# A change to a kernel

A Trainium2 kernel in raw Bass. Each change is traced through the code before it is run; then its result is given, and at the end why.

## The inputs

From the reference program:

~~~python
kernel_name = 'mk_cond_seq_d2_seqx_r8_4ff1f2'
~~~

The reference program's inputs, by name, type and shape:

~~~text
x: float32 [4, 256, 128]
itok_B_6_14: int32 [4]
condB_theta: float32 [4]
condB_phi: float32 [4]
L0_cond_ln_g: float32 [128]
L0_cond_ln_b: float32 [128]
L0_cond_subj_emb: float32 [32, 64]
L0_cond_hyp_w1: float32 [64, 128]
L0_cond_hyp_b1: float32 [128]
L0_cond_hyp_w2: float32 [128, 128]
L0_cond_hyp_b2: float32 [128]
L0_cond_sty_w1: float32 [128, 64]
L0_cond_sty_b1: float32 [64]
L0_cond_sty_w2: float32 [64, 256]
L0_cond_sty_b2: float32 [256]
L0_cond_router_w: float32 [128, 8]
L0_cond_exp_w1: float32 [8, 128, 512]
L0_cond_exp_b1: float32 [8, 512]
L0_cond_exp_w2: float32 [8, 512, 128]
L0_cond_exp_b2: float32 [8, 128]
~~~

## The kernel

This version passes the check below.

~~~python
from contextlib import ExitStack
import concourse.bass as bass
from concourse import mybir
ALU = mybir.AluOpType
ACT = mybir.ActivationFunctionType
F32 = mybir.dt.float32
F32R = mybir.dt.float32r
I32 = mybir.dt.int32
U32 = mybir.dt.uint32
P = 128
B = 4
T = 256
D = 128
E = 8
FF = 512
C = FF // P
NT = B * T // P
HALF = 512
TH = HALF // P
N = B * T
SUBJECTS, SE, SH = 32, 64, 128
UNITS = 2 * C
PASS = 2 * UNITS
AHEAD = 3
GATE_AT = 2
GATES_AT = 8
WCOLS = FF + C * D
IDENT, PARTNER = 0, 128
(LN_G, LN_B, HYP_B1, HYP_B2, STY_B1, STY_BG, STY_BB) = range(256, 263)
ANGLE = 263
ROUTER = ANGLE + B
EXPERT_NO = ROUTER + E
EXP_B2 = EXPERT_NO + E
NPAR = EXP_B2 + E
HYP_W2, STY_W1, HYP_W1, STY_W2, SUBJ = 0, 128, 192, 320, 576
NSUB = 640
LN_EPS, TIME_EPS, GAMMA_EPS = 1e-5, 1e-8, 1e-8
TWO_PI_HI = 6.28125
TWO_PI_LO = 0.0019353071795864769
ROUND = 12582912.0
PI_BELOW = 3.1415925
HALF_PI = 1.5707963267948966
def moe_rotate(nc, x, itok, params, subnet, experts, biases, out):
    with ExitStack() as ctx:
        def sb(name, shape, dt=F32):
            return ctx.enter_context(nc.sbuf_tensor(name, shape, dt))
        def sem(name):
            return ctx.enter_context(nc.semaphore(name))
        par = sb("par", [P, NPAR])
        sub = sb("sub", [P, NSUB])
        itok_i = sb("itok_i", [SUBJECTS, B], I32)
        itok_f = sb("itok_f", [SUBJECTS, B])
        row_no = sb("row_no", [SUBJECTS, 1])
        onehot = sb("onehot", [SUBJECTS, B])
        consts = sb("consts", [P, 4])
        eps_ln, eps_time, one, half_pi = (consts[:, i:i + 1] for i in range(4))
        x_tok = sb("x_tok", [P, NT, D])
        z_tok = sb("z_tok", [P, NT, D])
        out_tok = sb("out_tok", [P, NT, D])
        tok_part = sb("tok_part", [P, NT, 6])
        tok_stat = sb("tok_stat", [P, NT, 2])
        tok_ln = sb("tok_ln", [P, NT])
        tok_guess = sb("tok_guess", [P, NT])
        tok_tmp = sb("tok_tmp", [P, 2, NT])
        tok_rstd = sb("tok_rstd", [P, NT])
        h = sb("h", [P, N])
        feat_part = sb("feat_part", [P, B, 6])
        feat_stat = sb("feat_stat", [P, B, 2])
        feat_ln = sb("feat_ln", [P, B])
        feat_guess = sb("feat_guess", [P, B])
        feat_tmp = sb("feat_tmp", [P, 5, B])
        feat_shift = sb("feat_shift", [P, B])
        feat_scale = sb("feat_scale", [P, B])
        scaled = sb("scaled", [P, N])
        x_hi = sb("x_hi", [P, N], F32R)
        x_lo = sb("x_lo", [P, N], F32R)
        emb = sb("emb", [SE, B])
        hyp1 = sb("hyp1", [SH, B])
        hyp = sb("hyp", [SH, B])
        sty1 = sb("sty1", [SH // 2, B])
        gamma_raw = sb("gamma_raw", [P, B])
        beta = sb("beta", [P, B])
        sp_abs = sb("sp_abs", [P, B])
        sp_exp = sb("sp_exp", [P, B])
        sp_ln = sb("sp_ln", [P, B])
        sp_one = sb("sp_one", [P, B])
        sp_err = sb("sp_err", [P, B])
        sp_log1p = sb("sp_log1p", [P, B])
        gamma = sb("gamma", [P, B])
        router_hi = sb("router_hi", [P, E], F32R)
        router_lo = sb("router_lo", [P, E], F32R)
        logit_rows = sb("logit_rows", [E, N])
        logits = sb("logits", [P, NT, E])
        top = sb("top", [P, NT, 8])
        top_at = sb("top_at", [P, NT, 8], U32)
        top_at_f = sb("top_at_f", [P, NT, 2])
        gap = sb("gap", [P, NT])
        gap_exp = sb("gap_exp", [P, NT])
        gap_sum = sb("gap_sum", [P, NT])
        gates = sb("gates", [P, NT, 2])
        picked = sb("picked", [P, 2, NT, E])
        combine = sb("combine", [P, E, NT])
        combine_rows = sb("combine_rows", [E * NT, P])
        w_raw = [sb(f"w_raw{i}", [P, WCOLS]) for i in range(2)]
        w_hi = [sb(f"w_hi{i}", [P, WCOLS], F32R) for i in range(2)]
        w_lo = [sb(f"w_lo{i}", [P, WCOLS], F32R) for i in range(2)]
        bias = [sb(f"bias{i}", [P, C]) for i in range(2)]
        gate_all = [sb(f"gate_all{i}", [P, N]) for i in range(2)]
        hid = [sb(f"hid{i}", [P, HALF]) for i in range(4)]
        hid_hi = [sb(f"hid_hi{i}", [P, HALF], F32R) for i in range(4)]
        hid_lo = [sb(f"hid_lo{i}", [P, HALF], F32R) for i in range(4)]
        gated = [sb(f"gated{i}", [P, HALF]) for i in range(2)]
        held_out = [sb(f"held_out{i}", [P, HALF]) for i in range(2)]
        acc = [sb(f"acc{i}", [P, HALF]) for i in range(2)]
        angle = sb("angle", [P, 4, B])
        sin_a = sb("sin_a", [P, B])
        cos_a = sb("cos_a", [P, B])
        rot_tmp = sb("rot_tmp", [P, 2, B, D])
        rotation = sb("rotation", [P, B, D])
        ps_hid = [ctx.enter_context(nc.psum_tensor(f"ps_hid{i}", [P, HALF], F32)) for i in range(4)]
        ps_out = [ctx.enter_context(nc.psum_tensor(f"ps_out{i}", [P, HALF], F32)) for i in range(2)]
        ps_aux = [ctx.enter_context(nc.psum_tensor(f"ps_aux{i}", [P, HALF], F32)) for i in range(2)]
        ps_final = [ps_aux, ps_hid[:2]]
        ps_z = [*ps_out, *ps_hid[2:]]
        gate_dram = nc.dram_tensor("gate_dram", [E, N], F32, kind="Internal").ap()
        x_in = [sem(f"x_in{n}") for n in range(2)]
        par_in, sub_in, itok_in = sem("par_in"), sem("sub_in"), sem("itok_in")
        w_in = [sem(f"w_in{i}") for i in range(2)]
        bias_in = [sem(f"bias_in{i}") for i in range(2)]
        gate_in = [sem(f"gate_in{i}") for i in range(2)]
        gate_out = sem("gate_out")
        out_done = sem("out_done")
        pool_step = sem("pool_step")
        onehot_done, consts_done, angle_done, rotation_done = (
            sem("onehot_done"), sem("consts_done"), sem("angle_done"), sem("rotation_done"))
        w_hi0_done, w_hi1_done, w_lo_first = sem("w_hi0_done"), sem("w_hi1_done"), sem("w_lo_first")
        z_done, top_done, acc_by_pool = sem("z_done"), sem("top_done"), sem("acc_by_pool")
        pe_raw, pe_z, pe_mlp = sem("pe_raw"), sem("pe_z"), sem("pe_mlp")
        pe_logit_rows, pe_logits, pe_gates, pe_final = (
            sem("pe_logit_rows"), sem("pe_logits"), sem("pe_gates"), sem("pe_final"))
        layer1_done, layer2_done = sem("layer1_done"), sem("layer2_done")
        raw_copied, mlp_copied = sem("raw_copied"), sem("mlp_copied")
        act_step = sem("act_step")
        tok_guessed, feat_guessed, h_done, x_hi_done = (
            sem("tok_guessed"), sem("feat_guessed"), sem("h_done"), sem("x_hi_done"))
        softplus_parts, gap_exp_done = sem("softplus_parts"), sem("gap_exp_done")
        logit_rows_copied, gates_copied = sem("logit_rows_copied"), sem("gates_copied")
        w_hi_done, w_lo_done = sem("w_hi_done"), sem("w_lo_done")
        last_gated, held_done = sem("last_gated"), sem("held_done")
        act_done, hi_done, lo_done = sem("act_done"), sem("hi_done"), sem("lo_done")
        trig_done, out_copied = sem("trig_done"), sem("out_copied")
        dve_step = sem("dve_step")
        styled = sem("styled")
        tok_stats, feat_stats, scaled_done, x_lo_done = (
            sem("tok_stats"), sem("feat_stats"), sem("scaled_done"), sem("x_lo_done"))
        router_done, logits_copied, gap_done, combine_done = (
            sem("router_done"), sem("logits_copied"), sem("gap_done"), sem("combine_done"))
        gates_done = sem("gates_done")
        gated_done, acc_done = sem("gated_done"), sem("acc_done")
        out_view = out.rearrange("b (p j) d -> b p (j d)", p=P)
        ident = par[:, IDENT:IDENT + P]
        def w1(w, c):
            return w[:, c * P:(c + 1) * P]
        def w2(w, c):
            return w[:, FF + c * D:FF + (c + 1) * D]
        def half(a, n):
            return a[:, n * HALF:(n + 1) * HALF]
        block = ctx.enter_context(nc.Block())
        @block.sync
        def _(sp):
            for n in range(2):
                nc.sync.dma_start(x_tok[:, n * TH:(n + 1) * TH, :].rearrange("p (b j) d -> p b (j d)", b=2),
                                  x[2 * n:2 * n + 2].rearrange("b (p j) d -> p b (j d)", p=P)).then_inc(x_in[n], 16)
            nc.sync.dma_start(w_raw[0][:], experts[0]).then_inc(w_in[0], 16)
            nc.sync.dma_start(bias[0][:], biases[0]).then_inc(bias_in[0], 16)
            nc.sync.dma_start(bias[1][:], biases[1]).then_inc(bias_in[1], 16)
            nc.sync.dma_start(w_raw[1][:], experts[1]).then_inc(w_in[1], 16)
            for e in (0, 1):
                sp.wait_ge(w_lo_first, e + 1)
                nc.sync.dma_start(w_raw[e][:], experts[e + 2]).then_inc(w_in[e], 16)
            sp.wait_ge(gates_copied, 1)
            nc.sync.dma_start(gate_dram.rearrange("e (t p) -> (e t) p", p=P), combine_rows[:]).then_inc(gate_out, 16)
            sp.wait_ge(gate_out, 16)
            for e in (0, 1):
                nc.sync.dma_start(gate_all[e][:], gate_dram[e:e + 1, :].partition_broadcast(P)).then_inc(gate_in[e], 16)
            def prefetch(i, s, weights=True):
                e = 2 * i + s
                sp.wait_ge(act_done, UNITS * e)
                nc.sync.dma_start(bias[1 - s][:], biases[bass.ds(e + 1, 1)].rearrange("e p c -> (e p) c")).then_inc(bias_in[1 - s], 16)
                sp.wait_ge(gated_done, 2 * e)
                nc.sync.dma_start(gate_all[1 - s][:], gate_dram[bass.ds(e + 1, 1), :].partition_broadcast(P)).then_inc(gate_in[1 - s], 16)
                if weights:
                    sp.wait_ge(w_lo_done, e - 1)
                    nc.sync.dma_start(w_raw[s][:], experts[bass.ds(e + 2, 1)].rearrange("e p c -> (e p) c")).then_inc(w_in[s], 16)
            prefetch(0, 1, weights=False)
            with sp.Fori(1, 3) as i:
                prefetch(i, 0)
                prefetch(i, 1)
            prefetch(3, 0, weights=False)
            for b in (0, 1):
                sp.wait_ge(out_copied, b + 1)
                nc.sync.dma_start(out_view[b], out_tok[:, 2 * b:2 * b + 2, :].rearrange("p j d -> p (j d)")).then_inc(out_done, 16)
            sp.wait_ge(out_copied, 3)
            nc.sync.dma_start(out_view[2], out_tok[:, 4:6, :].rearrange("p j d -> p (j d)")).then_inc(out_done, 16)
            sp.wait_ge(out_done, 16 * B)
        @block.gpsimd
        def _(pool):
            steps = [0]
            def link(ins):
                steps[0] += 1
                ins.then_inc(pool_step, 1)
                pool.wait_ge(pool_step, steps[0])
            nc.gpsimd.dma_start(itok_i[:], itok.rearrange("(o b) -> o b", o=1).partition_broadcast(SUBJECTS)).then_inc(itok_in, 16)
            nc.gpsimd.memset(eps_ln, LN_EPS)
            nc.gpsimd.memset(eps_time, TIME_EPS)
            nc.gpsimd.memset(one, 1.0)
            nc.gpsimd.memset(half_pi, HALF_PI).then_inc(consts_done, 1)
            link(nc.gpsimd.iota(row_no[:], [[0, 1]], base=0, channel_multiplier=1, allow_small_or_imprecise_dtypes=True))
            pool.wait_ge(itok_in, 16)
            link(nc.gpsimd.tensor_copy(itok_f[:], itok_i[:]))
            nc.gpsimd.tensor_scalar(onehot[:], itok_f[:], row_no[:, 0:1], None, ALU.is_equal).then_inc(onehot_done, 1)
            pool.wait_ge(w_hi0_done, 1)
            nc.gpsimd.tensor_tensor(w_lo[0][:], w_raw[0][:], w_hi[0][:].bitcast(F32), ALU.subtract).then_inc(w_lo_first, 1)
            pool.wait_ge(w_in[1], 16)
            nc.gpsimd.tensor_copy(w_hi[1][:], w_raw[1][:]).then_inc(w_hi1_done, 1)
            pool.wait_ge(w_hi1_done, 1)
            nc.gpsimd.tensor_tensor(w_lo[1][:], w_raw[1][:], w_hi[1][:].bitcast(F32), ALU.subtract).then_inc(w_lo_first, 1)
            pool.wait_ge(par_in, 16)
            a = par[:, ANGLE:ANGLE + B]
            link(nc.gpsimd.tensor_scalar(angle[:, 0, :], a, 0.15915494309189535, ROUND, ALU.mult, ALU.add))
            link(nc.gpsimd.tensor_scalar(angle[:, 0, :], angle[:, 0, :], ROUND, None, ALU.subtract))
            link(nc.gpsimd.tensor_scalar(angle[:, 1, :], angle[:, 0, :], TWO_PI_HI, None, ALU.mult))
            link(nc.gpsimd.tensor_scalar(angle[:, 2, :], angle[:, 0, :], TWO_PI_LO, None, ALU.mult))
            link(nc.gpsimd.tensor_tensor(angle[:, 3, :], a, angle[:, 1, :], ALU.subtract))
            link(nc.gpsimd.tensor_tensor(angle[:, 1, :], angle[:, 3, :], angle[:, 2, :], ALU.subtract))
            nc.gpsimd.tensor_scalar(angle[:, 0, :], angle[:, 1, :], PI_BELOW, -PI_BELOW, ALU.min, ALU.max).then_inc(angle_done, 1)
            pool.wait_ge(top_done, 1)
            pool.wait_ge(gates_done, 1)
            for j in range(2):
                ins = nc.gpsimd.tensor_tensor(picked[:, j], picked[:, j], gates[:, :, j:j + 1].to_broadcast([P, NT, E]), ALU.mult)
            link(ins)
            nc.gpsimd.tensor_tensor(combine[:].rearrange("p e t -> p t e"), picked[:, 0], picked[:, 1], ALU.add).then_inc(combine_done, 1)
            for n in range(2):
                pool.wait_ge(raw_copied, n + 1)
                pool.wait_ge(gated_done, n + 1)
                nc.gpsimd.tensor_tensor(acc[n][:], acc[n][:], gated[n][:], ALU.add).then_inc(acc_by_pool, 1)
            pool.wait_ge(trig_done, 1)
            for b in range(B):
                nc.gpsimd.tensor_scalar(rot_tmp[:, 0, b, :], ident, cos_a[:, b:b + 1], None, ALU.mult)
                link(nc.gpsimd.tensor_scalar(rot_tmp[:, 1, b, :], par[:, PARTNER:PARTNER + D], sin_a[:, b:b + 1], None, ALU.mult))
            nc.gpsimd.tensor_tensor(rotation[:], rot_tmp[:, 0], rot_tmp[:, 1], ALU.add).then_inc(rotation_done, 1)
        @block.scalar
        def _(act):
            nc.scalar.dma_start(sub[:], subnet).then_inc(sub_in, 16)
            nc.scalar.dma_start(par[:], params).then_inc(par_in, 16)
            nc.scalar.preload_act_table_set("natural_log_exp_and_others")
            steps = [0]
            def link(ins):
                steps[0] += 1
                ins.then_inc(act_step, 1)
                act.wait_ge(act_step, steps[0])
            def copy_x_features(n):
                act.wait_ge(pe_raw, n + 1)
                nc.scalar.copy(acc[n][:], ps_aux[n][:]).then_inc(raw_copied, 1)
            def guess(n, stat, eps, ln, first, width, ready, done):
                act.wait_ge(ready, n + 1)
                s = slice(n * width, (n + 1) * width)
                link(nc.scalar.activation(ln[:, s], stat[:, s, 1], ACT.Ln, bias=eps))
                nc.scalar.activation(first[:, s], ln[:, s], ACT.Exp, scale=-0.5).then_inc(done, 1)
            def mlp(k, dst, rows, func, col):
                act.wait_ge(pe_mlp, k + 1)
                src = ps_hid[k // 5][0:rows, 8 * k:8 * k + B]
                if col is None:
                    ins = nc.scalar.copy(dst[:], src)
                else:
                    ins = nc.scalar.activation(dst[:], src, func, bias=par[0:rows, col:col + 1])
                ins.then_inc(mlp_copied, 1)
            def affine(b):
                act.wait_ge(pe_z, b + 1)
                nc.scalar.activation(h[:, b * T:(b + 1) * T], ps_z[b][:, 0:T], ACT.Identity, bias=par[:, LN_B:LN_B + 1],
                                     scale=par[:, LN_G:LN_G + 1]).then_inc(h_done, 1)
            def high_x(b):
                act.wait_ge(styled, b // 2 + 1)
                s = slice(b * T, (b + 1) * T)
                nc.scalar.activation(x_hi[:, s], h[:, s], ACT.Identity, bias=feat_shift[:, b:b + 1],
                                     scale=feat_scale[:, b:b + 1]).then_inc(x_hi_done, 1)
            act.wait_ge(consts_done, 1)
            guess(0, tok_stat, eps_ln, tok_ln, tok_guess, TH, tok_stats, tok_guessed)
            act.wait_ge(par_in, 16)
            mlp(0, emb, SE, None, None)
            mlp(1, hyp1, SH, ACT.Relu, HYP_B1)
            mlp(2, hyp, SH, ACT.Identity, HYP_B2)
            guess(1, tok_stat, eps_ln, tok_ln, tok_guess, TH, tok_stats, tok_guessed)
            mlp(3, sty1, SH // 2, ACT.Relu, STY_B1)
            affine(0)
            mlp(4, gamma_raw, P, ACT.Identity, STY_BG)
            mlp(5, beta, P, ACT.Identity, STY_BB)
            affine(1)
            act.wait_ge(mlp_copied, 6)
            link(nc.scalar.activation(sp_abs[:], gamma_raw[:], ACT.Abs))
            link(nc.scalar.activation(sp_exp[:], sp_abs[:], ACT.Exp, scale=-1.0))
            nc.scalar.activation(sp_ln[:], sp_exp[:], ACT.Ln, bias=one).then_inc(softplus_parts, 1)
            guess(0, feat_stat, eps_time, feat_ln, feat_guess, 2, feat_stats, feat_guessed)
            affine(2)
            affine(3)
            high_x(0)
            high_x(1)
            guess(1, feat_stat, eps_time, feat_ln, feat_guess, 2, feat_stats, feat_guessed)
            copy_x_features(0)
            high_x(2)
            high_x(3)
            copy_x_features(1)
            def unit(i, k, first=False, split_next=True):
                s, q = k // UNITS, k % 4
                u = PASS * i + k
                if k % UNITS == 0:
                    act.wait_ge(bias_in[s], 16 * (i + 1))
                act.wait_ge(layer1_done, u + 1)
                b1 = bias[s][:, k % C:k % C + 1]
                if q != 3:
                    if not (first and k < 4):
                        act.wait_ge(layer2_done, u - 3)
                    nc.scalar.activation(hid_hi[q][:], ps_hid[q][:], ACT.Relu, bias=b1)
                if not (first and k < 4):
                    act.wait_ge(lo_done, u - 3)
                nc.scalar.activation(hid[q][:], ps_hid[q][:], ACT.Relu, bias=b1).then_inc(act_done, 1)
                if k % UNITS == 3 and split_next and not (first and s == 0):
                    n = 1 - s
                    act.wait_ge(w_in[n], 16 * (i + 1 + s))
                    act.wait_ge(layer2_done, PASS * i + s * UNITS)
                    nc.scalar.copy(w_hi[n][:], w_raw[n][:]).then_inc(w_hi_done, 1)
            for k in range(PASS):
                unit(0, k, first=True)
                if k < 2:
                    act.wait_ge(pe_logit_rows, k + 1)
                    nc.scalar.copy(half(logit_rows, k), ps_aux[k][0:E, :]).then_inc(logit_rows_copied, 1)
                if k in (7, 11):
                    n = k // 4 - 1
                    act.wait_ge(layer2_done, C * (n + 1))
                    nc.scalar.copy(held_out[n][:], ps_out[n][:]).then_inc(held_done, 1)
                if k == 4:
                    act.wait_ge(gap_done, 1)
                    nc.scalar.activation(gap_exp[:], gap[:], ACT.Exp).then_inc(gap_exp_done, 1)
                if k == GATES_AT:
                    act.wait_ge(pe_gates, 1)
                    nc.scalar.copy(combine_rows[:], ps_aux[1][0:E * NT, 0:P]).then_inc(gates_copied, 1)
                if k == 12:
                    act.wait_ge(angle_done, 1)
                    nc.scalar.activation(sin_a[:], angle[:, 0, :], ACT.Sin)
                    link(nc.scalar.activation(angle[:, 1, :], angle[:, 0, :], ACT.Abs))
                    nc.scalar.activation(cos_a[:], angle[:, 1, :], ACT.Sin, bias=half_pi, scale=-1.0).then_inc(trig_done, 1)
            with act.Fori(1, 3) as i:
                for k in range(PASS):
                    unit(i, k)
            for k in range(PASS):
                unit(3, k, split_next=k < UNITS)
            for b in range(B):
                act.wait_ge(pe_final, b + 1)
                nc.scalar.copy(out_tok[:, 2 * b:2 * b + 2, :].rearrange("p j d -> p (j d)"),
                               ps_final[b // 2][b % 2][:, 0:2 * D]).then_inc(out_copied, 1)
            act.wait_ge(out_copied, 4)
            nc.scalar.dma_start(out_view[3], out_tok[:, 6:8, :].rearrange("p j d -> p (j d)")).then_inc(out_done, 16)
        @block.vector
        def _(dve):
            steps = [0]
            def link(ins):
                steps[0] += 1
                ins.then_inc(dve_step, 1)
                dve.wait_ge(dve_step, steps[0])
            def token_stats(*tiles):
                ins = None
                for t in tiles:
                    ins = nc.vector.bn_stats(tok_part[:, t, :], x_tok[:, t, :])
                return ins
            def join_token_stats(n):
                for t in range(n * TH, (n + 1) * TH):
                    ins = nc.vector.bn_aggr(tok_stat[:, t, :], tok_part[:, t, :])
                ins.then_inc(tok_stats, 1)
            def refine(n, stat, eps, first, tmp, width, guessed):
                s = slice(n * width, (n + 1) * width)
                dve.wait_ge(guessed, n + 1)
                link(nc.vector.scalar_tensor_tensor(tmp[:, 0, s], stat[:, s, 1], eps, first[:, s], ALU.add, ALU.mult))
                return nc.vector.scalar_tensor_tensor(tmp[:, 1, s], tmp[:, 0, s], -0.5, first[:, s], ALU.mult, ALU.mult)
            def token_rstd(n, meanwhile=()):
                s = slice(n * TH, (n + 1) * TH)
                dve.wait_ge(tok_guessed, n + 1)
                nc.vector.scalar_tensor_tensor(tok_tmp[:, 0, s], tok_stat[:, s, 1], eps_ln, tok_guess[:, s], ALU.add, ALU.mult).then_inc(dve_step, 1)
                token_stats(*meanwhile[:1])
                dve.wait_ge(dve_step, steps[0] + 1)
                nc.vector.scalar_tensor_tensor(tok_tmp[:, 1, s], tok_tmp[:, 0, s], -0.5, tok_guess[:, s], ALU.mult, ALU.mult).then_inc(dve_step, 1)
                token_stats(*meanwhile[1:])
                dve.wait_ge(dve_step, steps[0] + 2)
                steps[0] += 2
                link(nc.vector.scalar_tensor_tensor(tok_rstd[:, s], tok_tmp[:, 1, s], 1.5, tok_guess[:, s], ALU.add, ALU.mult))
            def normalise(b):
                for t in (2 * b, 2 * b + 1):
                    ins = nc.vector.tensor_scalar(z_tok[:, t, :], x_tok[:, t, :], tok_stat[:, t, 0:1], tok_rstd[:, t:t + 1],
                                                  ALU.subtract, ALU.mult)
                ins.then_inc(z_done, 1)
            def feature_stats(b):
                dve.wait_ge(h_done, b + 1)
                return nc.vector.bn_stats(feat_part[:, b, :], h[:, b * T:(b + 1) * T])
            def join_feature_stats(n):
                for b in (2 * n, 2 * n + 1):
                    ins = nc.vector.bn_aggr(feat_stat[:, b, :], feat_part[:, b, :])
                ins.then_inc(feat_stats, 1)
            def style(n):
                s = slice(2 * n, 2 * n + 2)
                dve.wait_ge(feat_guessed, n + 1)
                nc.vector.scalar_tensor_tensor(feat_tmp[:, 2, s], gamma[:, s], GAMMA_EPS, feat_guess[:, s], ALU.add, ALU.mult).then_inc(dve_step, 1)
                steps[0] += 1
                refined = refine(n, feat_stat, eps_time, feat_guess, feat_tmp, 2, feat_guessed)
                steps[0] += 1
                refined.then_inc(dve_step, 1)
                link(nc.vector.tensor_tensor(feat_tmp[:, 3, s], feat_stat[:, s, 0], feat_tmp[:, 2, s], ALU.mult))
                nc.vector.scalar_tensor_tensor(feat_tmp[:, 4, s], feat_tmp[:, 1, s], 1.5, feat_tmp[:, 3, s], ALU.add, ALU.mult)
                link(nc.vector.scalar_tensor_tensor(feat_scale[:, s], feat_tmp[:, 1, s], 1.5, feat_tmp[:, 2, s], ALU.add, ALU.mult))
                nc.vector.tensor_tensor(feat_shift[:, s], beta[:, s], feat_tmp[:, 4, s], ALU.subtract).then_inc(styled, 1)
                dve.wait_ge(styled, n + 1)
                for b in (2 * n, 2 * n + 1):
                    c = slice(b * T, (b + 1) * T)
                    nc.vector.tensor_scalar(scaled[:, c], h[:, c], feat_scale[:, b:b + 1], feat_shift[:, b:b + 1],
                                            ALU.mult, ALU.add).then_inc(scaled_done, 1)
            def low_x(n):
                for b in (2 * n, 2 * n + 1):
                    c = slice(b * T, (b + 1) * T)
                    dve.wait_ge(x_hi_done, b + 1)
                    dve.wait_ge(scaled_done, b + 1)
                    ins = nc.vector.tensor_tensor(x_lo[:, c], scaled[:, c], x_hi[:, c].bitcast(F32), ALU.subtract)
                ins.then_inc(x_lo_done, 1)
            dve.wait_ge(x_in[0], 16)
            link(token_stats(0, 1, 2, 3))
            join_token_stats(0)
            dve.wait_ge(x_in[1], 16)
            token_stats(4, 5)
            token_rstd(0, meanwhile=(6, 7))
            normalise(0)
            join_token_stats(1)
            normalise(1)
            dve.wait_ge(w_in[0], 16)
            nc.vector.tensor_copy(w_hi[0][:], w_raw[0][:]).then_inc(w_hi0_done, 1)
            feature_stats(0)
            token_rstd(1)
            normalise(2)
            link(feature_stats(1))
            join_feature_stats(0)
            normalise(3)
            dve.wait_ge(softplus_parts, 1)
            link(nc.vector.tensor_scalar(sp_one[:], sp_exp[:], 1.0, None, ALU.add))
            link(nc.vector.scalar_tensor_tensor(sp_err[:], sp_one[:], -1.0, sp_exp[:], ALU.add, ALU.subtract))
            link(nc.vector.tensor_tensor(sp_log1p[:], sp_ln[:], sp_err[:], ALU.subtract))
            link(nc.vector.scalar_tensor_tensor(gamma[:], gamma_raw[:], 0.0, sp_log1p[:], ALU.max, ALU.add))
            style(0)
            feature_stats(2)
            low_x(0)
            link(feature_stats(3))
            join_feature_stats(1)
            dve.wait_ge(par_in, 16)
            link(nc.vector.tensor_copy(router_hi[:], par[:, ROUTER:ROUTER + E]))
            nc.vector.tensor_tensor(router_lo[:], par[:, ROUTER:ROUTER + E], router_hi[:].bitcast(F32), ALU.subtract).then_inc(router_done, 1)
            style(1)
            low_x(1)
            def pick_experts():
                dve.wait_ge(pe_logits, 1)
                link(nc.vector.tensor_copy(logits[:].rearrange("p t e -> p (t e)"), ps_aux[0][:, 0:NT * E]))
                for t in range(NT):
                    ins = nc.vector.max(top[:, t, :], logits[:, t, :])
                link(ins)
                nc.vector.tensor_tensor(gap[:], top[:, :, 1], top[:, :, 0], ALU.subtract).then_inc(gap_done, 1)
                for t in range(NT):
                    ins = nc.vector.max_index(top_at[:, t, :], top[:, t, :], logits[:, t, :])
                link(ins)
                link(nc.vector.tensor_copy(top_at_f[:], top_at[:, :, 0:2]))
                numbers = par[:, EXPERT_NO:EXPERT_NO + E].unsqueeze(1).to_broadcast([P, NT, E])
                for j in range(2):
                    ins = nc.vector.tensor_tensor(picked[:, j], numbers, top_at_f[:, :, j:j + 1].to_broadcast([P, NT, E]), ALU.is_equal)
                ins.then_inc(top_done, 1)
            def top_gates():
                dve.wait_ge(gap_exp_done, 1)
                link(nc.vector.tensor_scalar(gap_sum[:], gap_exp[:], 1.0, None, ALU.add))
                link(nc.vector.reciprocal(gates[:, :, 0], gap_sum[:]))
                nc.vector.tensor_tensor(gates[:, :, 1], gap_exp[:], gates[:, :, 0], ALU.mult).then_inc(gates_done, 1)
            def gate_output(i, g, held=False):
                s, n = g // 2, g % 2
                if held:
                    dve.wait_ge(held_done, g + 1)
                else:
                    dve.wait_ge(layer2_done, PASS * i + C * (g + 1))
                if n == 0:
                    dve.wait_ge(gate_in[s], 16 * (i + 1))
                nc.vector.scalar_tensor_tensor(gated[n][:], held_out[n][:] if held else ps_out[n][:], par[:, bass.ds(EXP_B2 + 2 * i + s, 1)],
                                               half(gate_all[s], n), ALU.add, ALU.mult).then_inc(gated_done, 1)
            def add_output(i, g):
                n = g % 2
                dve.wait_ge(gated_done, 4 * i + g + 1)
                nc.vector.tensor_tensor(acc[n][:], acc[n][:], gated[n][:], ALU.add).then_inc(acc_done, 1)
            def unit(i, k, first=False, split_next=True):
                s, q = k // UNITS, k % 4
                u = PASS * i + k
                dve.wait_ge(act_done, u + 1)
                if not (first and k < 4):
                    dve.wait_ge(layer2_done, u - 3)
                if q == 3:
                    nc.vector.tensor_copy(hid_hi[q][:], hid[q][:]).then_inc(hi_done, 1)
                    dve.wait_ge(hi_done, 4 * i + k // 4 + 1)
                nc.vector.tensor_tensor(hid_lo[q][:], hid[q][:], hid_hi[q][:].bitcast(F32), ALU.subtract).then_inc(lo_done, 1)
                if k % UNITS == 4 and split_next and not (first and s == 0):
                    n = 1 - s
                    dve.wait_ge(w_hi_done, 2 * i + s)
                    nc.vector.tensor_tensor(w_lo[n][:], w_raw[n][:], w_hi[n][:].bitcast(F32), ALU.subtract).then_inc(w_lo_done, 1)
            def group_end(i, k):
                i, g = (i, k // 4 - 1) if k >= 4 else (i - 1, 3)
                if k % 4 == GATE_AT:
                    gate_output(i, g)
                if k % 4 == 3:
                    add_output(i, g)
            for k in range(PASS):
                unit(0, k, first=True)
                if k == 2:
                    pick_experts()
                if k == 3:
                    top_gates()
                if k == 11:
                    gate_output(0, 0, held=True)
                if k == 12:
                    gate_output(0, 1, held=True)
                if k > 12:
                    if k % 4 == GATE_AT:
                        dve.wait_ge(acc_by_pool, 2)
                    group_end(0, k)
            with dve.Fori(1, 3) as i:
                for k in range(PASS):
                    unit(i, k)
                    group_end(i, k)
            for k in range(PASS):
                unit(3, k, split_next=k < UNITS)
                group_end(3, k)
            dve.wait_ge(layer2_done, 4 * PASS)
            for j in range(2):
                c = slice(j * T, (j + 1) * T)
                nc.vector.scalar_tensor_tensor(gated[1][:, c], ps_out[1][:, c], par[:, EXP_B2 + E - 1:EXP_B2 + E],
                                               gate_all[1][:, HALF + j * T:HALF + (j + 1) * T], ALU.add, ALU.mult).then_inc(last_gated, 1)
        @block.tensor
        def _(pe):
            def raw_transposes(n):
                pe.wait_ge(x_in[n], 16)
                for j in range(TH):
                    ins = nc.tensor.transpose(ps_aux[n][:, j * P:(j + 1) * P], x_tok[:, n * TH + j, :], ident)
                ins.then_inc(pe_raw, 1)
            def z_transposes(b):
                pe.wait_ge(z_done, b + 1)
                for j in range(2):
                    ins = nc.tensor.transpose(ps_z[b][:, j * P:(j + 1) * P], z_tok[:, 2 * b + j, :], ident)
                ins.then_inc(pe_z, 1)
            def mlp(k, rows, weight, moving, need):
                if need:
                    pe.wait_ge(mlp_copied, need)
                nc.tensor.matmul(ps_hid[k // 5][0:rows, 8 * k:8 * k + B], weight, moving, start=True, stop=True).then_inc(pe_mlp, 1)
            def split_product(out_, hi, lo, moving_hi, moving_lo, start, stop):
                nc.tensor.matmul(out_, hi, moving_hi, start=start, stop=False)
                nc.tensor.matmul(out_, hi, moving_lo, start=False, stop=False)
                return nc.tensor.matmul(out_, lo, moving_hi, start=False, stop=stop)
            def logit_rows_of(n):
                pe.wait_ge(x_lo_done, n + 1)
                pe.wait_ge(raw_copied, n + 1)
                split_product(ps_aux[n][0:E, :], router_hi[:], router_lo[:], half(x_hi, n), half(x_lo, n), True, True).then_inc(pe_logit_rows, 1)
            def logit_transposes():
                pe.wait_ge(logit_rows_copied, 2)
                for t in range(NT):
                    ins = nc.tensor.transpose(ps_aux[0][:, t * E:(t + 1) * E], logit_rows[:, t * P:(t + 1) * P], par[0:E, IDENT:IDENT + E])
                ins.then_inc(pe_logits, 1)
            def gate_transposes():
                pe.wait_ge(combine_done, 1)
                nc.tensor.transpose(ps_aux[1][0:E * NT, 0:P], combine[:].rearrange("p e t -> p (e t)"), ident).then_inc(pe_gates, 1)
            def layer1(i, k, first=False):
                kk = k % PASS
                s, n, c, q = kk // UNITS, kk // C % 2, kk % C, kk % 4
                u = PASS * i + k
                if kk % UNITS == 0:
                    if first and k < PASS:
                        pe.wait_ge(w_lo_first, s + 1)
                    else:
                        pe.wait_ge(w_lo_done, 2 * i + k // UNITS - 1)
                if first and k == 4:
                    pe.wait_ge(x_lo_done, 2)
                if not (first and k < 4):
                    pe.wait_ge(act_done, u - 3)
                split_product(ps_hid[q][:], w1(w_hi[s], c), w1(w_lo[s], c), half(x_hi, n), half(x_lo, n), True, True).then_inc(layer1_done, 1)
            def layer2(i, k, first=False):
                s, n, c, q = k // UNITS, k // C % 2, k % C, k % 4
                pe.wait_ge(lo_done, PASS * i + k + 1)
                if c == 0 and first and k >= UNITS:
                    pe.wait_ge(held_done, k // C - 1)
                if c == 0 and not first:
                    pe.wait_ge(gated_done, 4 * i + k // C - 1)
                split_product(ps_out[n][:], w2(w_hi[s], c), w2(w_lo[s], c), hid_hi[q][:], hid_lo[q][:], c == 0, c == C - 1).then_inc(layer2_done, 1)
            def final(n, last):
                src = gated[1] if last else acc[n]
                if not last:
                    pe.wait_ge(rotation_done, 1)
                    pe.wait_ge(act_done, E * UNITS)
                    pe.wait_ge(acc_done, 13 - n)
                for j in range(TH):
                    b = (n * TH + j) // 2
                    if last and j % 2 == 0:
                        pe.wait_ge(last_gated, j // 2 + 1)
                    ins = nc.tensor.matmul(ps_final[n][j // 2][:, j % 2 * D:(j % 2 + 1) * D], src[:, j * P:(j + 1) * P],
                                           rotation[:, b, :], start=n == 0 or not last and j % 2 == 0,
                                           stop=last or n == 0, skip_group_check=n == 1)
                    if j % 2 and (last or n == 0):
                        ins.then_inc(pe_final, 1)
            pe.wait_ge(onehot_done, 1)
            pe.wait_ge(sub_in, 16)
            mlp(0, SE, sub[0:SUBJECTS, SUBJ:SUBJ + SE], onehot[:], 0)
            pe.wait_ge(par_in, 16)
            mlp(1, SH, sub[0:SE, HYP_W1:HYP_W1 + SH], emb[:], 1)
            mlp(2, SH, sub[:, HYP_W2:HYP_W2 + SH], hyp1[:], 2)
            mlp(3, SH // 2, sub[:, STY_W1:STY_W1 + SH // 2], hyp[:], 3)
            z_transposes(0)
            mlp(4, P, sub[0:SH // 2, STY_W2:STY_W2 + D], sty1[:], 4)
            mlp(5, P, sub[0:SH // 2, STY_W2 + D:STY_W2 + 2 * D], sty1[:], 4)
            z_transposes(1)
            z_transposes(2)
            z_transposes(3)
            raw_transposes(0)
            raw_transposes(1)
            pe.wait_ge(mlp_copied, 6)
            pe.wait_ge(x_lo_done, 1)
            for k in range(AHEAD):
                if k == 2:
                    pe.wait_ge(h_done, B)
                layer1(0, k, first=True)
                if k == 0:
                    pe.wait_ge(router_done, 1)
                    logit_rows_of(0)
            for k in range(PASS):
                layer1(0, k + AHEAD, first=True)
                if k == 0:
                    logit_rows_of(1)
                layer2(0, k, first=True)
                if k == 1:
                    logit_transposes()
                if k == 5:
                    gate_transposes()
            with pe.Fori(1, 3) as i:
                for k in range(PASS):
                    layer1(i, k + AHEAD)
                    layer2(i, k)
            for k in range(PASS):
                if k + AHEAD < PASS:
                    layer1(3, k + AHEAD)
                layer2(3, k)
                if k == PASS - 2:
                    final(1, False)
            final(0, False)
            final(1, True)
def _pack(inputs):
    import numpy as np
    f = {k: np.asarray(v) for k, v in inputs.items()}
    g = lambda name: f["L0_cond_" + name]
    params = np.zeros((P, NPAR), np.float32)
    params[:, IDENT:IDENT + P] = np.eye(P)
    for d in range(P):
        params[d, PARTNER + (d ^ 1)] = 1.0 if d % 2 else -1.0
    for col, name in ((LN_G, "ln_g"), (LN_B, "ln_b"), (HYP_B1, "hyp_b1"), (HYP_B2, "hyp_b2")):
        params[:, col] = g(name)
    params[:SH // 2, STY_B1] = g("sty_b1")
    params[:, STY_BG] = g("sty_b2")[:D]
    params[:, STY_BB] = g("sty_b2")[D:]
    for d in range(P):
        params[d, ANGLE:ANGLE + B] = f["condB_theta"] if d % 4 < 2 else f["condB_phi"]
    params[:, ROUTER:ROUTER + E] = g("router_w")
    params[:, EXP_B2:EXP_B2 + E] = g("exp_b2").T
    params[:, EXPERT_NO:EXPERT_NO + E] = np.arange(E)
    subnet = np.zeros((P, NSUB), np.float32)
    subnet[:, HYP_W2:HYP_W2 + SH] = g("hyp_w2")
    subnet[:, STY_W1:STY_W1 + SH // 2] = g("sty_w1")
    subnet[:SE, HYP_W1:HYP_W1 + SH] = g("hyp_w1")
    subnet[:SH // 2, STY_W2:STY_W2 + 2 * D] = g("sty_w2")
    subnet[:SUBJECTS, SUBJ:SUBJ + SE] = g("subj_emb")
    w1 = g("exp_w1")
    w2 = g("exp_w2").reshape(E, C, P, D).transpose(0, 2, 1, 3).reshape(E, P, C * D)
    experts = np.ascontiguousarray(np.concatenate([w1, w2], axis=2))
    biases = g("exp_b1").reshape(E, C, P).transpose(0, 2, 1)
    return {"x": np.ascontiguousarray(f["x"]), "itok": np.ascontiguousarray(f["itok_B_6_14"]), "params": params,
            "subnet": subnet, "experts": experts, "biases": np.ascontiguousarray(biases)}
def kernel(**inputs):
    import numpy as np
    import concourse.bacc as bacc
    from concourse.bass_utils import run_bass_kernel_spmd
    nc = bacc.Bacc("TRN2", target_bir_lowering=False, num_devices=1)
    arrays, args = {}, {}
    for name, a in _pack(inputs).items():
        arrays["in_" + name] = a
        args[name] = nc.dram_tensor("in_" + name, a.shape, mybir.dt.from_np(a.dtype), kind="ExternalInput").ap()
    args["out"] = nc.dram_tensor("out_y", (B, T, D), mybir.dt.from_np(np.dtype("float32")), kind="ExternalOutput").ap()
    moe_rotate(nc, **args)
    r = run_bass_kernel_spmd(nc, [arrays], core_ids=[0])
    return r.results[0]["out_y"]
~~~

## The check

Each version is built for the chip and then run in the instruction-level simulator with its race detector on. The run must end, and the outputs must be finite and agree with the reference within bounds. A version can fail by a data race, a semaphore race, a deadlock, NaN or inf, wrong values, a read of memory that it has not written, or a refusal by the build. The simulator fills memory that was never written with NaN and refuses most reads of bytes that still belong to an earlier tile.

## Change 1, to the kernel above

~~~diff
--- before.py
+++ after.py
@@ -241,7 +241,7 @@
             link(ins)
             nc.gpsimd.tensor_tensor(combine[:].rearrange("p e t -> p t e"), picked[:, 0], picked[:, 1], ALU.add).then_inc(combine_done, 1)
             for n in range(2):
-                pool.wait_ge(raw_copied, n + 1)
+                pool.wait_ge(pe_raw, n + 1)
                 pool.wait_ge(gated_done, n + 1)
                 nc.gpsimd.tensor_tensor(acc[n][:], acc[n][:], gated[n][:], ALU.add).then_inc(acc_by_pool, 1)
             pool.wait_ge(trig_done, 1)
@@ -259,9 +259,6 @@
                 steps[0] += 1
                 ins.then_inc(act_step, 1)
                 act.wait_ge(act_step, steps[0])
-            def copy_x_features(n):
-                act.wait_ge(pe_raw, n + 1)
-                nc.scalar.copy(acc[n][:], ps_aux[n][:]).then_inc(raw_copied, 1)
             def guess(n, stat, eps, ln, first, width, ready, done):
                 act.wait_ge(ready, n + 1)
                 s = slice(n * width, (n + 1) * width)
@@ -284,32 +281,27 @@
                 s = slice(b * T, (b + 1) * T)
                 nc.scalar.activation(x_hi[:, s], h[:, s], ACT.Identity, bias=feat_shift[:, b:b + 1],
                                      scale=feat_scale[:, b:b + 1]).then_inc(x_hi_done, 1)
+            mlp(0, emb, SE, None, None)
             act.wait_ge(consts_done, 1)
             guess(0, tok_stat, eps_ln, tok_ln, tok_guess, TH, tok_stats, tok_guessed)
             act.wait_ge(par_in, 16)
-            mlp(0, emb, SE, None, None)
             mlp(1, hyp1, SH, ACT.Relu, HYP_B1)
             mlp(2, hyp, SH, ACT.Identity, HYP_B2)
+            affine(0)
+            mlp(3, sty1, SH // 2, ACT.Relu, STY_B1)
             guess(1, tok_stat, eps_ln, tok_ln, tok_guess, TH, tok_stats, tok_guessed)
-            mlp(3, sty1, SH // 2, ACT.Relu, STY_B1)
-            affine(0)
+            affine(1)
             mlp(4, gamma_raw, P, ACT.Identity, STY_BG)
-            mlp(5, beta, P, ACT.Identity, STY_BB)
-            affine(1)
-            act.wait_ge(mlp_copied, 6)
-            link(nc.scalar.activation(sp_abs[:], gamma_raw[:], ACT.Abs))
+            link(nc.scalar.activation(sp_abs[:], ps_hid[0][:, 32:32 + B], ACT.Abs, bias=par[:, STY_BG:STY_BG + 1]))
             link(nc.scalar.activation(sp_exp[:], sp_abs[:], ACT.Exp, scale=-1.0))
             nc.scalar.activation(sp_ln[:], sp_exp[:], ACT.Ln, bias=one).then_inc(softplus_parts, 1)
+            mlp(5, beta, P, ACT.Identity, STY_BB)
             guess(0, feat_stat, eps_time, feat_ln, feat_guess, 2, feat_stats, feat_guessed)
             affine(2)
             affine(3)
             high_x(0)
             high_x(1)
             guess(1, feat_stat, eps_time, feat_ln, feat_guess, 2, feat_stats, feat_guessed)
-            copy_x_features(0)
-            high_x(2)
-            high_x(3)
-            copy_x_features(1)
             def unit(i, k, first=False, split_next=True):
                 s, q = k // UNITS, k % 4
                 u = PASS * i + k
@@ -331,6 +323,9 @@
                     nc.scalar.copy(w_hi[n][:], w_raw[n][:]).then_inc(w_hi_done, 1)
             for k in range(PASS):
                 unit(0, k, first=True)
+                if k == 0:
+                    high_x(2)
+                    high_x(3)
                 if k < 2:
                     act.wait_ge(pe_logit_rows, k + 1)
                     nc.scalar.copy(half(logit_rows, k), ps_aux[k][0:E, :]).then_inc(logit_rows_copied, 1)
@@ -435,8 +430,8 @@
             token_stats(4, 5)
             token_rstd(0, meanwhile=(6, 7))
             normalise(0)
+            normalise(1)
             join_token_stats(1)
-            normalise(1)
             dve.wait_ge(w_in[0], 16)
             nc.vector.tensor_copy(w_hi[0][:], w_raw[0][:]).then_inc(w_hi0_done, 1)
             feature_stats(0)
@@ -467,6 +462,7 @@
                     ins = nc.vector.max(top[:, t, :], logits[:, t, :])
                 link(ins)
                 nc.vector.tensor_tensor(gap[:], top[:, :, 1], top[:, :, 0], ALU.subtract).then_inc(gap_done, 1)
+            def place_experts():
                 for t in range(NT):
                     ins = nc.vector.max_index(top_at[:, t, :], top[:, t, :], logits[:, t, :])
                 link(ins)
@@ -519,6 +515,8 @@
                 if k == 2:
                     pick_experts()
                 if k == 3:
+                    place_experts()
+                if k == 4:
                     top_gates()
                 if k == 11:
                     gate_output(0, 0, held=True)
@@ -556,13 +554,13 @@
                 if need:
                     pe.wait_ge(mlp_copied, need)
                 nc.tensor.matmul(ps_hid[k // 5][0:rows, 8 * k:8 * k + B], weight, moving, start=True, stop=True).then_inc(pe_mlp, 1)
-            def split_product(out_, hi, lo, moving_hi, moving_lo, start, stop):
+            def split_product(out_, hi, lo, moving_hi, moving_lo, start, stop, half_ready=None):
                 nc.tensor.matmul(out_, hi, moving_hi, start=start, stop=False)
-                nc.tensor.matmul(out_, hi, moving_lo, start=False, stop=False)
-                return nc.tensor.matmul(out_, lo, moving_hi, start=False, stop=stop)
+                nc.tensor.matmul(out_, lo, moving_hi, start=False, stop=False)
+                if half_ready:
+                    pe.wait_ge(x_lo_done, half_ready)
+                return nc.tensor.matmul(out_, hi, moving_lo, start=False, stop=stop)
             def logit_rows_of(n):
-                pe.wait_ge(x_lo_done, n + 1)
-                pe.wait_ge(raw_copied, n + 1)
                 split_product(ps_aux[n][0:E, :], router_hi[:], router_lo[:], half(x_hi, n), half(x_lo, n), True, True).then_inc(pe_logit_rows, 1)
             def logit_transposes():
                 pe.wait_ge(logit_rows_copied, 2)
@@ -581,11 +579,12 @@
                         pe.wait_ge(w_lo_first, s + 1)
                     else:
                         pe.wait_ge(w_lo_done, 2 * i + k // UNITS - 1)
-                if first and k == 4:
-                    pe.wait_ge(x_lo_done, 2)
+                if first and k in (0, 4):
+                    pe.wait_ge(x_hi_done, k // 2 + 2)
                 if not (first and k < 4):
                     pe.wait_ge(act_done, u - 3)
-                split_product(ps_hid[q][:], w1(w_hi[s], c), w1(w_lo[s], c), half(x_hi, n), half(x_lo, n), True, True).then_inc(layer1_done, 1)
+                split_product(ps_hid[q][:], w1(w_hi[s], c), w1(w_lo[s], c), half(x_hi, n), half(x_lo, n), True, True,
+                              half_ready=n + 1 if first and k in (0, 4) else None).then_inc(layer1_done, 1)
             def layer2(i, k, first=False):
                 s, n, c, q = k // UNITS, k // C % 2, k % C, k % 4
                 pe.wait_ge(lo_done, PASS * i + k + 1)
@@ -612,20 +611,17 @@
             pe.wait_ge(onehot_done, 1)
             pe.wait_ge(sub_in, 16)
             mlp(0, SE, sub[0:SUBJECTS, SUBJ:SUBJ + SE], onehot[:], 0)
-            pe.wait_ge(par_in, 16)
             mlp(1, SH, sub[0:SE, HYP_W1:HYP_W1 + SH], emb[:], 1)
             mlp(2, SH, sub[:, HYP_W2:HYP_W2 + SH], hyp1[:], 2)
+            pe.wait_ge(par_in, 16)
+            z_transposes(0)
             mlp(3, SH // 2, sub[:, STY_W1:STY_W1 + SH // 2], hyp[:], 3)
-            z_transposes(0)
+            z_transposes(1)
             mlp(4, P, sub[0:SH // 2, STY_W2:STY_W2 + D], sty1[:], 4)
             mlp(5, P, sub[0:SH // 2, STY_W2 + D:STY_W2 + 2 * D], sty1[:], 4)
-            z_transposes(1)
             z_transposes(2)
             z_transposes(3)
-            raw_transposes(0)
-            raw_transposes(1)
             pe.wait_ge(mlp_copied, 6)
-            pe.wait_ge(x_lo_done, 1)
             for k in range(AHEAD):
                 if k == 2:
                     pe.wait_ge(h_done, B)
@@ -635,13 +631,17 @@
                     logit_rows_of(0)
             for k in range(PASS):
                 layer1(0, k + AHEAD, first=True)
-                if k == 0:
+                if k == 1:
                     logit_rows_of(1)
                 layer2(0, k, first=True)
-                if k == 1:
+                if k == 2:
                     logit_transposes()
                 if k == 5:
                     gate_transposes()
+                if k == 9:
+                    raw_transposes(0)
+                    pe.wait_ge(gates_copied, 1)
+                    raw_transposes(1)
             with pe.Fori(1, 3) as i:
                 for k in range(PASS):
                     layer1(i, k + AHEAD)
~~~

### Trace

1. Hunks in order.
 - Pool: the seed wait moves from `raw_copied` to `pe_raw`; the `acc[n]` add is kept.
 - ACT: `copy_x_features` is deleted (`ps_aux[n]`, `acc[n]`, `raw_copied`).
 - ACT prologue: the mlp, affine and guess calls are reordered, `sp_abs` now reads `ps_hid[0][:, 32:36]` with a bias, and both copy calls go. `high_x(2)` and `high_x(3)` move after `unit(0, 0)`.
 - DVE: `normalise(1)` comes before `join_token_stats(1)`; `place_experts` is split out at k=3 and `top_gates` moves to k=4.
 - PE: `split_product` is reordered with `half_ready`; `logit_rows_of` loses its two waits; `layer1` waits on `x_hi_done`; the prologue is reordered.
 - PE: `logit_rows_of(1)` moves to k=1, `logit_transposes` to k=2, and the raw transposes to k=9.

2. ACT/PE prologue: can the new order lock?
 - ACT runs mlp0, guess0, mlp1, mlp2, affine0, mlp3, guess1, affine1, mlp4, `sp_abs`, mlp5.
 - PE runs mlp0, mlp1, mlp2, z0, mlp3, z1, mlp4, mlp5.
 - z0 needs `z_done` 1, which needs `tok_guessed` 1 from guess0, and that needs `tok_stats` 1, behind mlp0 and `consts_done` 1 on ACT.
 - z1 needs `z_done` 2, and `normalise(1)` now precedes the second join. guess1 needs `tok_stats` 2, which follows with no ACT dependence beyond guess0.
 - No cycle appears.

3. `par_in` moved on PE: mlp1 and mlp2 read only `sub`, `emb` and `hyp1`. The first use of `ident` is z0, after the wait. On ACT, mlp0 is a copy without `par`, and mlp1's bias follows `act.wait_ge(par_in, 16)`. This closes.

4. `sp_abs` from PSUM: mlp4 writes `8 * k` = column 32 of `ps_hid[0]`, and ACT's mlp4 has already waited `pe_mlp` 5.
 - Could PE write that bank meanwhile? mlp5 goes to `ps_hid[5 // 5]`, bank 1. The next write to `ps_hid[0]` is `layer1(0, 0)`, behind `pe.wait_ge(mlp_copied, 6)`, and ACT issues that sixth copy after `sp_abs` and its link.
 - The Trainium skill (PSUM) says collisions go by bank and quadrant; these banks differ.
 - The bias operand is [128,1] and legal.

5. `beta` is now copied after `softplus_parts` is raised. DVE reads it in `style(0)` only after `feat_guessed` 1. ACT raises that after mlp5 in its strict FIFO and after a linked Ln. `gamma_raw` precedes `softplus_parts`. Both close.

6. `layer1` first trips. At k=0 the wait is `x_hi_done` >= 2, then two matmuls on x_hi, then `x_lo_done` >= 1, then the x_lo matmul.
 - At k=4, n=1: `x_hi_done` >= 4, then `x_lo_done` >= 2. k=1..3 follow k=0 on PE.
 - `logit_rows_of(0)` runs after k=0 and `logit_rows_of(1)` after k=4, in loop trip 1. Their removed x_lo waits are covered by earlier waits on the same queue.

7. Do ACT and PE lock around `high_x(2)`?
 - `unit(0, 0)` needs `layer1_done` 1, already given. `high_x(2)` and `high_x(3)` need `styled` 2. DVE's `style(1)` needs `feat_guessed` 2, issued before the units.
 - ACT then waits `pe_logit_rows` 1, given after k=0. After `unit(0, 1)` it waits `pe_logit_rows` 2.
 - PE trip 0 needs `lo_done` 1, which DVE's unit 0 gives after `low_x(1)` (`x_hi_done` 4 reached). PE trip 1 needs `act_done` 1 for k=4, then issues the second logit rows. This completes.

8. Logit and gate path.
 - PE trip 2: layer2 needs `lo_done` 3, DVE's unit 2, which stands before `pick_experts`. The transposes need `logit_rows_copied` 2, given at ACT k=1.
 - ACT k=4 waits `gap_done`, raised at DVE k=2. DVE k=4 waits `gap_exp_done` after `act_done` 5. Pool then gets `top_done` and `gates_done`, so `combine_done` meets PE trip 5.
 - ACT k=8 waits `pe_gates`. Its layer1(0, 8) was issued in PE trip 5 before the gate transpose. No cycle.

9. Raw transposes at k=9. `ps_aux[0]` was last read by DVE's `logits` copy, linked before `top_done`. PE's trip 5 wait on `combine_done` stands after that. `ps_aux[1]` was last read by the `combine_rows` copy, covered by `pe.wait_ge(gates_copied, 1)`. PE writes are ordered after both readers. `pe_raw` reaches 1, then 2.

10. Who now consumes those transposes, and who fills `acc`?
 - The only pre-change producer was `nc.scalar.copy(acc[n][:], ps_aux[n][:]).then_inc(raw_copied, 1)`, with both calls removed. The added lines hold no write to `acc`.
 - Remaining touches of `acc[0]`: Pool's `tensor_tensor(acc[n][:], acc[n][:], gated[n][:], ALU.add)`, DVE's `add_output` of the same form, and `final` as `src`.
 - The first of these is Pool's, and DVE's `group_end` starts at k > 12, with a wait on `acc_by_pool` 2 at k=14.
 - Pool n=0 waits `pe_raw` >= 1 (PE trip 9) and `gated_done` >= 1 (DVE k=11). Both arrive, and it reads all 128 × 512 floats of `acc[0]`, which nothing has written.

11. Does the wait on `pe_raw` supply data by another route? It says only that `ps_aux[n]` holds x transposed. Pool's operands are `acc` and `gated`, both SBUF. `raw_copied` has no waiter left, so its missing increment does not hang anything. `acc[1]` has the same fault one trip later, and the residual x would never reach the output.

12. Is the read reached? `held_done` 1 comes at ACT k=7 once `layer2_done` is 4. `gate_in[0]` comes from sync after `gates_copied`. DVE k=11 waits `act_done` 12, which ACT can give. PE trip 9 waits `gates_copied`, given at ACT k=8. Steps 2 to 9 show no earlier stop or unordered access.

13. Forecast: the certain fault on every schedule is Pool's first read of the never-written `acc[0]`. The fill there is NaN and would spread through `acc[0]` to the output, but the unwritten read comes first. The reordering elsewhere appears sound.

Verdict before the run: it reads memory that it has not written, or goes out of bounds (chance of passing: 2 in 100).

### Result

The version read memory that it had not written, or went out of bounds.

~~~text
RuntimeError: Attempt to read data for sbuf tensor acc0 (id: 86) accessed memory that's uninitialized
~~~

## Trying a fix

Step 10 found this fault: `acc0` in the message is `acc[0]`, first read by Pool's add. A repair needs a copy from `ps_aux[n]`, which Pool cannot reach; ACT can make it after units 12 and 13, with `raw_copied` again gating Pool. The same copy mends `acc[1]`.

~~~diff
--- before.py
+++ after.py
@@ -242,5 +242,5 @@
             nc.gpsimd.tensor_tensor(combine[:].rearrange("p e t -> p t e"), picked[:, 0], picked[:, 1], ALU.add).then_inc(combine_done, 1)
             for n in range(2):
-                pool.wait_ge(pe_raw, n + 1)
+                pool.wait_ge(raw_copied, n + 1)
                 pool.wait_ge(gated_done, n + 1)
                 nc.gpsimd.tensor_tensor(acc[n][:], acc[n][:], gated[n][:], ALU.add).then_inc(acc_by_pool, 1)
@@ -260,4 +260,7 @@
                 ins.then_inc(act_step, 1)
                 act.wait_ge(act_step, steps[0])
+            def copy_x_features(n):
+                act.wait_ge(pe_raw, n + 1)
+                nc.scalar.copy(acc[n][:], ps_aux[n][:]).then_inc(raw_copied, 1)
             def guess(n, stat, eps, ln, first, width, ready, done):
                 act.wait_ge(ready, n + 1)
@@ -340,4 +343,6 @@
                     act.wait_ge(pe_gates, 1)
                     nc.scalar.copy(combine_rows[:], ps_aux[1][0:E * NT, 0:P]).then_inc(gates_copied, 1)
+                if k in (12, 13):
+                    copy_x_features(k - 12)
                 if k == 12:
                     act.wait_ge(angle_done, 1)
~~~

Each `acc[n]` is filled before Pool adds to it. The new waits should not lock: PE trip 9 needs `lo_done` 10 and `gates_copied` 1, both available before ACT leaves unit 12, and DVE wants `acc_by_pool` 2 only at k=14. The chain through `acc_done` orders the `ps_aux` reads before `final`. The remaining risk is a hidden race in the reordered prologue or the moved logit path. Chance of passing: 87 in 100.

The patched version passed the check.

The run confirms that both `acc[n]` are filled and that the reordered prologue and logit path pass with this repair; it was not run on a chip. The patch cures the fault and adds only the data's own order. The forecast's "both available before ACT leaves unit 12" is false for `lo_done` 10: unit 12 waits for 9. The tenth needs no later ACT work, so nothing locks. A DVE copy is another place.

## Why change 1 failed

An in-place add does not initialise its buffer, and a semaphore carries no data: `pe_raw` reports a write to PSUM, not to `acc[n]`. That follows from the code, and the check refuses the unwritten read. Before the change, ACT copied after `pe_raw`, and Pool waited for that copy through `raw_copied`.

A chip would be harmed: by the code, `acc` would start from whatever SBUF held and the x term would be missing from the output. Chip behaviour is not run.

The trace in hindsight. The forecast was right, and step 10 decided it. Step 11 rightly refused `pe_raw` as a source of data, and step 12 rightly showed that the add is reached.

The failing run could not test what comes after the read. The patched version passed the same check to the end, which bears out the forecast that the reordering elsewhere appears sound, with the repair in place.

To carry over. When a change deletes the copy that first fills an in-place accumulator, whether or not it also moves a consumer's wait, check which remaining instruction writes that buffer before its first read-modify-write, not only whether the wait is met.
